# A change to a kernel

A Trainium2 kernel in raw Bass. Each change is traced through the code before it is run; then its result is given, and at the end why.

## The inputs

From the reference program:

~~~python
kernel_name = 'mk_cond_seq_d2_seqx_r4_045e4b'
~~~

The reference program's inputs, by name, type and shape:

~~~text
x: float32 [32, 256, 256]
cond_256: float32 [32, 64]
L0_cond_norm_w: float32 [256, 64]
L0_cond_up_w: float32 [2048, 256]
L0_cond_down_w: float32 [256, 1024]
L1_cond_Wd: float32 [128, 256]
L1_cond_bd: float32 [128]
L1_cond_Wu: float32 [256, 128]
L1_cond_bu: float32 [256]
L1_cond_Wdd: float32 [32768, 64]
L1_cond_bdd: float32 [32768]
L1_cond_Wdu: float32 [32768, 64]
L1_cond_bdu: float32 [32768]
~~~

## The kernel

This version passes the check below. Parts that the changes do not touch are left out, as marked.

~~~python
from contextlib import ExitStack
import concourse.bass as bass
from concourse import mybir
F32 = mybir.dt.float32
F16 = mybir.dt.float16
BF16 = mybir.dt.bfloat16
I32 = mybir.dt.int32
ALU = mybir.AluOpType
ACT = mybir.ActivationFunctionType
AX = mybir.AxisListType
P = 128
B, S, D = 32, 256, 256
C = 64
FF = 1024
BN = 128
TPB = S // P
NT = B * TPB
KD = D // P
JF = FF // P
NC = FF // 512
DELTA_SCALE = 0.1
RMS_EPS = 1e-6
QUANT_EPS = 1e-5
QMAX = 127.0
ROUND = 1.5 * 2.0 ** 23
RSQRT_GUESS = float(0x5F3759DF)
GCH = 16
BCH = 8
CHUNK = GCH * P
NGC = P // GCH
NBK = P // BCH
NGEN = 2 * NGC
GENERATED = 2 * NGEN
POOL_COLS = 1152
POOL_PIECES = 4
U_SCALE = 256.0
W_SCALE = 256.0
C_SCALE = 16.0
A_SCALE = 256.0
XT_SLOTS = 2
XN_SLOTS = 4
QT_SLOTS = 3
AM_SLOTS = 8
# ... lines 44 to 46 left out
AD_SLOTS = 3
OUT_SLOTS = 3
N_BASE = 4
N_SMALL = 2
N_NEWTON = 11
IDLE_FIRST = 9
IDLE_SECOND = 4
LAST_T = NT - 1
LAST_B = B - 1
HALF = FF // 2
ACT_COLS = 3 * P
PIECE = HALF // 2
DOWN = 3
FIRST = 4
CHUNK_STEP = [FIRST + 1 + q for q in range(NGEN)]
def adapter_step(b):
    return max(2 * b + 7, CHUNK_STEP[-1] + 4 + (4 * b + 2) // 3)
ADAPT = [adapter_step(b) for b in range(B)]
def adapter_splits(s):
    return [b for b in range(B) if (min(ADAPT[b] - 2, NT - 4 + b - (B - 4)) if b < LAST_B else NT - 2) == s]
def scales(s):
    return [b for b in range(3, B) if 2 * b - 2 == s]
def downs(s, c):
    late = {(4, 1): [0], (5, 0): [1], (5, 1): [2]}
    return late.get((s, c), [s - DOWN] if c == 0 and s - DOWN >= 3 else [])
def residuals(s):
    return {4: [0], 5: [1]}.get(s, [s - DOWN] if s - DOWN >= 3 else [])
def chunk(s, lag):
    return [q for q in range(NGEN) if CHUNK_STEP[q] + lag == s]
def sequences(s, lead):
    return [b for b in range(B) if ADAPT[b] - lead == s]
def outputs(s):
    return sequences(s, -1)
def split_tiles(s):
    return [t for t in range(NT) if max(ADAPT[t // TPB] - 4 + t % TPB, t + DOWN) == s]
def after(engine, semaphore, count):
    if count > 0:
        engine.wait_ge(semaphore, count)
def build(nc, xT, xn, condT, norm_wT, up_wT, down_wT, WdT, bd, WuT, bu, WddT, bddT, WduT, bduT, out):
    with ExitStack() as ctx:
        def sb(name, shape, dt):
            return ctx.enter_context(nc.sbuf_tensor(name, shape, dt))
        def sem(name):
            return ctx.enter_context(nc.semaphore(name))
# ... lines 91 to 96 left out
        cdiag_hi = sb("cdiag_hi", [P, 2, B], F16)
        cdiag_lo = sb("cdiag_lo", [P, 2, B], F16)
        scaleT = sb("scaleT", [P, KD, B], F32)
        stage = sb("stage", [P, 2, CHUNK], F32)
        wsplit = sb("wsplit", [P, 2, 2, CHUNK], F16)
# ... lines 102 to 105 left out
        base = sb("base", [P, 2, 256], F32)
        adapt = sb("adapt", [P, 2, B, 256], F32)
# ... lines 108 to 130 left out
        bias_raw = x1[:, JF + 1:JF + 3]
# ... lines 132 to 145 left out
        bank = [ctx.enter_context(nc.psum_tensor(f"bank{i}", [P, 512], F32)) for i in range(8)]
# ... lines 147 to 150 left out
        gen_ps = [bank[5], bank[6], bank[7]]
# ... lines 152 to 181 left out
        base_ready = sem("base_ready")
        w_scaled = sem("w_scaled")
        w_hi_p = sem("w_hi_p")
        w_hi_v = sem("w_hi_v")
        w_lo_v = sem("w_lo_v")
        w_lo_p = sem("w_lo_p")
        gen_full = sem("gen_full")
        gen_done = sem("gen_done")
        first_xs_hi = sem("first_xs_hi")
        xs_hi_done = sem("xs_hi_done")
# ... lines 192 to 224 left out
        qT_a_done = sem("qT_a_done")
        qT_v_done = sem("qT_v_done")
        late_x1_hi_done = sem("late_x1_hi_done")
        last_x1_hi_done = sem("last_x1_hi_done")
        late_lo_done = sem("late_lo_done")
        x_turned = sem("x_turned")
        x61T_done = sem("x61T_done")
        x62T_done = sem("x62T_done")
        x63T_hi_done = sem("x63T_hi_done")
        x63T_lo_done = sem("x63T_lo_done")
        stored_last = sem("stored_last")
        mid_done = sem("mid_done")
        o_full = sem("o_full")
        outb_done = sem("outb_done")
        out_done = sem("out_done")
        stored = [sem(f"stored{i}") for i in range(OUT_SLOTS)]
        def u_banks(t, c):
            return (second_val[c], second_gate[c]) if t == 1 else (u_val[c], u_gate[c])
        def gel_of(t, c):
            return second_gel[:, c] if t == 1 else gel[:, c]
        def hid_of(t):
            return early_hid[t - 2] if t in (2, 3) else hid[:, t % 2]
        def up_part(part, c, k):
            return part[:, c, k].rearrange("p v f -> p (v f)")
        def slot_count(n, slots):
            return 16 * (n // slots + 1)
        def ad_views(b, w):
            src = adapt[:, w, b, :].rearrange("p (x h m) -> p h x m", h=2, x=NBK)
            hi, lo = (part[:, w].rearrange("p (h x m) -> p h x m", h=2, x=NBK) for part in ad_parts(b))
            return src, hi, lo
        def ad_parts(b):
            if b >= B - 2:
                return late_ad_hi[:, b - B + 2], late_ad_lo[:, b - B + 2]
            return ad_hi[:, b % AD_SLOTS], ad_lo[:, b % AD_SLOTS]
        def mids(b):
            return (late_mid, late_mid_hi, late_mid_lo) if b in (B - 3, LAST_B) else (mid[:], mid_hi[:], mid_lo[:])
        block = ctx.enter_context(nc.Block())
        @block.sync
        def _(sp):
            def load_x(b):
                after(sp, xs_done, b - XT_SLOTS + 1)
                sp.dma_start(xT_s[:, b % XT_SLOTS], xT[b]).then_inc(ld_xT[b % XT_SLOTS], 16)
                after(sp, x1_done, (b - XN_SLOTS + 1) * TPB)
                sp.dma_start(xn_s[:, b % XN_SLOTS], xn[b]).then_inc(ld_xn[b % XN_SLOTS], 16)
            def load_chunk(q):
                after(sp, w_lo_v, q - 1)
                after(sp, w_lo_p, q - 1)
                src, at = (WddT, q) if q < NGC else (WduT, q - NGC)
                sp.dma_start(stage[:, q % 2, :], src[:, at * CHUNK:(at + 1) * CHUNK]).then_inc(ld_stage[q % 2], 16)
            def transpose_q(t):
                sp.wait_ge(qn_done, t + 1)
                after(sp, y_full, t - QT_SLOTS + 1)
                sp.sem_inc(turn)
                sp.dma_start(qT[:, t % QT_SLOTS], qn[:, t % 2], transpose=True).then_inc(qT_done[t % QT_SLOTS], 16)
            def transpose_x1(t):
                if t < LAST_T - 4:
                    sp.wait_ge(x1_lo_done, t + 1)
                else:
                    sp.wait_ge(late_lo_done, t - LAST_T + 5)
                after(sp, mid_full, t // TPB - X1T_SLOTS + 1)
                sp.sem_inc(turn)
                sp.dma_start(x1T[:, t // TPB % X1T_SLOTS, :, t % TPB], x1n[:, t % X1N_SLOTS].rearrange("p h d -> p (h d)"),
                             transpose=True).then_inc(x1T_done[t % X1N_SLOTS], 16)
            def store(b):
                sp.wait_ge(out_done, b + 1)
                sp.dma_start(out[b], out_s[:, b % OUT_SLOTS]).then_inc(stored[b % OUT_SLOTS], 16)
            def store_last_first():
                sp.wait_ge(out_done, B)
                sp.dma_start(out[LAST_B, :, 0], late_out[:, 0]).then_inc(stored_last, 16)
# ... lines 294 to 300 left out
            for i in range(2):
                part = slice(i * JF * D // 2, (i + 1) * JF * D // 2)
                sp.dma_start(raw_down[:, part], down_wT[:, part]).then_inc(ld_down[i], 16)
            load_x(2)
            for i, (w, b) in enumerate(((WdT, bddT), (WuT, bduT))):
                sp.dma_start(base[:, i, :], w).then_inc(ld_base, 16)
                sp.dma_start(bias_raw[:, i], b).then_inc(ld_base, 16)
            load_chunk(0)
            sp.dma_start(bd_col[:], bd).then_inc(ld_small, 16)
            sp.dma_start(bu_row[:], bu.to_broadcast([P, D])).then_inc(ld_small, 16)
            load_chunk(1)
            load_x(3)
            for s in range(NT):
# ... lines 314 to 317 left out
                for b in sequences(s, -2):
                    store(b)
                if s % TPB == 0 and 3 < s // TPB + 2 < B:
                    load_x(s // TPB + 2)
                for q in chunk(s, -2):
# ... lines 323 to 329 left out
            for i in range(OUT_SLOTS):
                sp.wait_ge(stored[i], 16 * len(range(i, B - 2, OUT_SLOTS)))
            sp.wait_ge(stored_last, 16 * (TPB + 1))
        @block.gpsimd
        def _(pool):
            nc.gpsimd.memset(threehalf[:], 1.5).then_inc(const_ready, 1)
            nc.gpsimd.memset(zero[:], 0.0).then_inc(const_ready, 1)
            nc.gpsimd.memset(cdiag_hi[:], 0.0).then_inc(const_ready, 1)
            nc.gpsimd.memset(cdiag_lo[:], 0.0).then_inc(const_ready, 1)
            nc.gpsimd.memset(ones[:], 1.0).then_inc(const_ready, 1)
            def low_part(q):
                pool.wait_ge(w_hi_p, q + 1)
                piece = POOL_COLS // POOL_PIECES
                for i in range(POOL_PIECES):
                    cols = slice(CHUNK - POOL_COLS + i * piece, CHUNK - POOL_COLS + (i + 1) * piece)
                    ins = nc.gpsimd.tensor_tensor(wsplit[:, q % 2, 1, cols], stage[:, q % 2, cols],
                                                  wsplit[:, q % 2, 0, cols], ALU.subtract)
                ins.then_inc(w_lo_p, 1)
            def rsqrt(b):
                nh, y, tmp = nwt[:, 1], nwt[:, 2], nwt[:, 3]
                pool.wait_ge(guess_done, b * 2 + 2)
                for n in range(3):
                    at = (b - 1) * N_NEWTON + 4 * n
                    if n:
                        pool.wait_ge(newton, at)
                    nc.gpsimd.tensor_tensor(tmp, y, y, ALU.mult).then_inc(newton, 1)
                    pool.wait_ge(newton, at + 1)
                    nc.gpsimd.tensor_tensor(tmp, tmp, nh, ALU.mult).then_inc(newton, 1)
                    pool.wait_ge(newton, at + 2)
                    nc.gpsimd.tensor_tensor(tmp, tmp, threehalf[:], ALU.add).then_inc(newton, 1)
                    pool.wait_ge(newton, at + 3)
                    if n < 2:
                        nc.gpsimd.tensor_tensor(y, y, tmp, ALU.mult).then_inc(newton, 1)
                    else:
                        after(pool, hid_done, (b - XN_SLOTS + 1) * TPB * NC)
                        nc.gpsimd.tensor_tensor(rms[:, b % XN_SLOTS], y, tmp, ALU.mult).then_inc(rms_done, 1)
            def dequantization(t):
                if t == 0:
                    pool.wait_ge(tern_ready, 1)
                pool.wait_ge(amax127_done, t + 1)
                a = amax[:, t % AM_SLOTS]
                nc.gpsimd.tensor_tensor(a[:, 3:4], a[:, 1:2], wsum[:, 1:2], ALU.mult).then_inc(deq_done, 1)
            def adapter_low(b):
                pool.wait_ge(ad_hi_done, b * 2 + 2)
                for w in range(2):
                    src, hi, lo = ad_views(b, w)
                    ins = nc.gpsimd.tensor_tensor(lo, src, hi, ALU.subtract)
                ins.then_inc(ad_done, 1)
            def identity():
                pool.wait_ge(const_ready, 5)
                for out_i in (ident, ident_b[:]):
                    nc.gpsimd.affine_select(out_i, ones[:], [[-1, P]], ALU.is_equal, 0.0, base=0, channel_multiplier=1
                                            ).then_inc(ident_ready, 1)
            def residual_low(t):
                if t < LAST_T - 2:
                    pool.wait_ge(x1_hi_done, t + 1)
                else:
                    pool.wait_ge(late_x1_hi_done, t - LAST_T + 3)
                parts = x1n[:, t % X1N_SLOTS]
                nc.gpsimd.tensor_tensor(parts[:, 1], x1[:, t % X1_SLOTS], parts[:, 0], ALU.subtract
                                        ).then_inc(late_lo_done, 1)
            def output_bias_last(i):
                pool.wait_ge(x1_done, LAST_T + i)
                nc.gpsimd.tensor_tensor(late_out[:, i], x1[:, (LAST_T - 1 + i) % X1_SLOTS], bu_row[:], ALU.add
                                        ).then_inc(outb_done, 1)
            def output_bias(b):
                if b == 0:
                    pool.wait_ge(ld_small, 16 * N_SMALL)
                pool.wait_ge(x1_done, b * TPB + TPB)
                after(pool, stored[b % OUT_SLOTS], 16 * (b // OUT_SLOTS))
                for i in range(TPB):
                    nc.gpsimd.tensor_tensor(out_s[:, b % OUT_SLOTS, i], x1[:, (b * TPB + i) % X1_SLOTS], bu_row[:], ALU.add
                                            ).then_inc(outb_done, 1)
            def output_bias_tile(b, i):
                pool.wait_ge(x1_done, b * TPB + i + 1)
                pool.wait_ge(stored[b % OUT_SLOTS], 16 * (b // OUT_SLOTS))
                nc.gpsimd.tensor_tensor(out_s[:, b % OUT_SLOTS, i], x1[:, (b * TPB + i) % X1_SLOTS], bu_row[:], ALU.add
                                        ).then_inc(outb_done, 1)
            def base_sum():
                pool.wait_ge(ld_base, 16 * N_BASE)
                nc.gpsimd.tensor_scalar(bias_raw, bias_raw, DELTA_SCALE, None, ALU.mult).then_inc(base_ready, 1)
                pool.wait_ge(base_ready, 1)
                nc.gpsimd.tensor_tensor(base[:], base[:], bias_raw, ALU.add).then_inc(base_ready, 1)
                pool.wait_ge(base_ready, 2)
                nc.gpsimd.tensor_scalar(base[:], base[:], A_SCALE, None, ALU.mult).then_inc(base_ready, 1)
            def split_cond():
                pool.wait_ge(ld_cond, 16 * 2)
                pool.wait_ge(ld_cond_again, 16)
                nc.gpsimd.tensor_scalar(cond16[:], cond2[:], C_SCALE, None, ALU.mult).then_inc(cond16_ready, 1)
                pool.wait_ge(const_ready, 4)
                pool.wait_ge(cond16_ready, 1)
                for half in range(2):
                    rows = slice(half * C, (half + 1) * C)
                    nc.gpsimd.tensor_scalar(cdiag_hi[rows, half], cond16[rows], 1.0, None, ALU.mult
                                            ).then_inc(cdiag_ready, 1)
                pool.wait_ge(cdiag_ready, 2)
                for half in range(2):
                    rows = slice(half * C, (half + 1) * C)
                    nc.gpsimd.tensor_tensor(cdiag_lo[rows, half], cond16[rows], cdiag_hi[rows, half], ALU.subtract
                                            ).then_inc(cdiag_ready, 1)
                pool.wait_ge(cdiag_ready, 4)
            def middle_low(b):
                pool.wait_ge(relu_done, b * 2 + 2)
                whole, hi, lo = mids(b)
                nc.gpsimd.tensor_tensor(lo, whole, hi, ALU.subtract).then_inc(mid_done, 1)
            split_cond()
            rsqrt(1)
            rsqrt(2)
            for t in range(FIRST - 2):
                dequantization(t)
            for s in range(FIRST, NT):
                for b in sequences(s, -1):
# ... lines 442 to 451 left out
                if s == LAST_T - 1:
                    residual_low(LAST_T - 4)
                for b in adapter_splits(s):
                    adapter_low(b)
                if s == NT - 4:
                    identity()
            output_bias(B - 3)
            dequantization(LAST_T - 1)
            residual_low(LAST_T - 3)
            middle_low(B - 4)
            dequantization(LAST_T)
            residual_low(LAST_T - 2)
            output_bias_tile(B - 2, 1)
            middle_low(B - 3)
            residual_low(LAST_T - 1)
            output_bias_tile(B - 2, 0)
            output_bias_last(0)
            output_bias_last(1)
            middle_low(B - 2)
        @block.scalar
        def _(act):
            def high_part(q):
                act.wait_ge(ld_stage[q % 2], slot_count(q, 2))
                after(act, gen_full, 2 * q - 2)
                first, rest = slice(CHUNK - POOL_COLS, CHUNK), slice(0, CHUNK - POOL_COLS)
                nc.scalar.activation(stage[:, q % 2, first], stage[:, q % 2, first], ACT.Copy, scale=W_SCALE
                                     ).then_inc(w_scaled, 1)
                nc.scalar.activation(wsplit[:, q % 2, 0, rest], stage[:, q % 2, rest], ACT.Copy, scale=W_SCALE
                                     ).then_inc(w_hi_v, 1)
                act.wait_ge(w_scaled, q + 1)
                nc.scalar.copy(wsplit[:, q % 2, 0, first], stage[:, q % 2, first]).then_inc(w_hi_p, 1)
            def scaled_high(b):
                act.wait_ge(scale_ready, 1)
                act.wait_ge(ld_xT[b % XT_SLOTS], slot_count(b, XT_SLOTS))
                after(act, u_full, (b - 1) * TPB * NC)
                for k in range(KD):
                    nc.scalar.activation(xs_hi[:, b % 2, k], xT_s[:, b % XT_SLOTS, k], ACT.Copy,
                                         scale=scaleT[:, k, b:b + 1]).then_inc(xs_hi_done, 1)
            def squares(b):
                after(act, sq_done, b * TPB)
                act.wait_ge(ld_xn[b % XN_SLOTS], slot_count(b, XN_SLOTS))
                after(act, ms_done, b - XN_SLOTS + 1)
                for i in range(TPB):
                    nc.scalar.activation(sq_junk[:, i], xn_s[:, b % XN_SLOTS, i], ACT.Square,
                                         accum_out=ssum[:, b % XN_SLOTS, i:i + 1]).then_inc(sq_done, 1)
            def gelu(t, c):
                if c == 0 and t % TPB == 0:
                    act.wait_ge(rms_done, t // TPB + 1)
                held = 0 if t == 2 else t - 1
                if t != 1:
                    after(act, hid_done, held * NC + c + 1)
                act.wait_ge(u_full, (c * TPB + t if t < TPB else t * NC + c) + 1)
                nc.scalar.activation(gel_of(t, c), u_banks(t, c)[1][:], ACT.Gelu,
                                     scale=rms[:, t // TPB % XN_SLOTS, t % TPB:t % TPB + 1]).then_inc(gelu_done, 1)
            def gelu_piece(i):
                after(act, hid_done, LAST_T * NC)
                act.wait_ge(u_full, LAST_T * NC + 2 + i)
                nc.scalar.activation(gel[:, 1, i * PIECE:(i + 1) * PIECE], piece_gate[i][:, 0:PIECE], ACT.Gelu,
                                     scale=rms[:, LAST_B % XN_SLOTS, LAST_T % TPB:LAST_T % TPB + 1]).then_inc(gelu_done, 1)
            def quantize(t):
                act.wait_ge(qscale_done, t + 1)
                part = hid_of(t)[:, 0:ACT_COLS] if t == LAST_T else hid_of(t)
                nc.scalar.activation(part, part, ACT.Copy, bias=ROUND,
                                     scale=amax[:, t % AM_SLOTS, 2:3]).then_inc(q_done, 1)
            def quantized(t):
                act.wait_ge(q_done, t + 1)
                if t >= 2:
                    act.wait_ge(qT_done[(t - 2) % QT_SLOTS], slot_count(t - 2, QT_SLOTS))
                cols = slice(0, ACT_COLS if t == LAST_T else FF)
                nc.scalar.activation(qn[:, t % 2, cols], hid_of(t)[:, cols], ACT.Copy, bias=-ROUND).then_inc(qn_done, 1)
            def residual_high(t):
                act.wait_ge(x1_done, t + 1)
                if t >= X1N_SLOTS:
                    act.wait_ge(x1T_done[t % X1N_SLOTS], slot_count(t - X1N_SLOTS, X1N_SLOTS))
                nc.scalar.copy(x1n[:, t % X1N_SLOTS, 0], x1[:, t % X1_SLOTS]).then_inc(x1_hi_done, 1)
            def qT_evacuate():
                act.wait_ge(y_full, LAST_T - QT_SLOTS + 1)
                for i in range(2):
                    act.wait_ge(q_turned, 2 * i + 2)
                    nc.scalar.copy(qT[:, LAST_T % QT_SLOTS, 2 * i:2 * i + 2].rearrange("p f q -> p (f q)"),
                                   qT_ps[i][:, 0:2 * P]).then_inc(qT_a_done, 1)
            def x61_evacuate():
                act.wait_ge(mid_full, B - 2 - X1T_SLOTS + 1)
                act.wait_ge(x_turned, 1)
                nc.scalar.copy(x1T[:, (B - 2) % X1T_SLOTS, :, 1], x61_ps[:].rearrange("p (c q) -> p c q", q=P)
                               ).then_inc(x61T_done, 1)
            def residual_high_last():
                act.wait_ge(x1_done, LAST_T + 1)
                act.wait_ge(x1T_done[LAST_T % X1N_SLOTS], slot_count(LAST_T - X1N_SLOTS, X1N_SLOTS))
                nc.scalar.copy(x1n[:, LAST_T % X1N_SLOTS, 0], x1[:, LAST_T % X1_SLOTS]).then_inc(last_x1_hi_done, 1)
            def x63_evacuate():
                act.wait_ge(mid_full, LAST_B - X1T_SLOTS + 1)
                act.wait_ge(x_turned, 3)
                nc.scalar.copy(x1T[:, LAST_B % X1T_SLOTS, 0:KD, 1],
                               x63_hi_ps[:, 0:KD * P].rearrange("p (c q) -> p c q", q=P)).then_inc(x63T_hi_done, 1)
                act.wait_ge(x_turned, 4)
                nc.scalar.copy(x1T[:, LAST_B % X1T_SLOTS, KD:2 * KD, 1],
                               x63_lo_ps[:, 0:KD * P].rearrange("p (c q) -> p c q", q=P)).then_inc(x63T_lo_done, 1)
            def relu_last():
                act.wait_ge(mid_done, B - 2)
                act.wait_ge(o_full, B - 2)
                for i in range(TPB):
                    cols = slice(i * P, (i + 1) * P)
                    act.wait_ge(mid_full, LAST_B + 1 + i)
                    nc.scalar.activation(late_mid[:, cols], last_mid_ps[i][:, 0:P], ACT.Relu, bias=bd_col[:, 0:1],
                                         scale=1.0 / A_SCALE).then_inc(relu_done, 1)
            def relu(b):
                if b == 0:
# ... lines 560 to 567 left out
                for dst in mids(b)[0:2]:
                    nc.scalar.activation(dst, mid_ps[:, 0:S], ACT.Relu, bias=bd_col[:, 0:1],
                                         scale=1.0 / A_SCALE).then_inc(relu_done, 1)
            act.dma_start(normw, norm_wT).then_inc(ld_cond, 16)
            act.dma_start(cond2[C:2 * C, :], condT).then_inc(ld_cond_again, 16)
            act.wait_ge(const_ready, 2)
            nc.scalar.activation(warm[:], zero[:], ACT.Gelu)
            def absolute_sum(i):
                part = slice(i * JF * D // 2, (i + 1) * JF * D // 2)
                act.wait_ge(ld_down[i], 16)
                nc.scalar.activation(tern[:].rearrange("p j d -> p (j d)")[:, part], raw_down[:, part], ACT.Abs,
                                     accum_out=wsum[:, 3 * i:3 * i + 1]).then_inc(absum_ready, 1)
# ... lines 580 to 604 left out
            for s in range(FIRST, NT):
# ... lines 606 to 620 left out
                for q in chunk(s, 0):
                    high_part(q)
                if s % TPB == 0 and 1 < s // TPB + 1 < B:
                    scaled_high(s // TPB + 1)
                for b in scales(s + 1):
# ... lines 626 to 634 left out
            residual_high_last()
            relu(B - 2)
            x63_evacuate()
            relu_last()
            act.wait_ge(out_done, B - 1)
            act.dma_start(out[B - 2], out_s[:, (B - 2) % OUT_SLOTS]).then_inc(stored_last, 16)
            act.wait_ge(out_done, B + 1)
            act.dma_start(out[LAST_B, :, 1], late_out[:, 1]).then_inc(stored_last, 16)
        @block.vector
        def _(dve):
            dve.wait_ge(scale_full, 1)
            nc.vector.tensor_scalar(scaleT[:], mid_ps[:, 0:KD * B].rearrange("p (k b) -> p k b", k=KD),
                                    1.0, None, ALU.add).then_inc(scale_ready, 1)
            def first_scaled_high():
                dve.wait_ge(scale_ready, 1)
                dve.wait_ge(ld_xT[0], 16)
                for k in range(KD):
                    nc.vector.tensor_scalar(xs_hi[:, 0, k], xT_s[:, 0, k], scaleT[:, k, 0:1], None, ALU.mult
                                            ).then_inc(first_xs_hi, 1)
            def low_part(q):
                cols = slice(0, CHUNK - POOL_COLS)
                dve.wait_ge(w_hi_v, q + 1)
                nc.vector.scalar_tensor_tensor(out=wsplit[:, q % 2, 1, cols], in0=stage[:, q % 2, cols], scalar=W_SCALE,
                                               in1=wsplit[:, q % 2, 0, cols], op0=ALU.mult, op1=ALU.subtract
                                               ).then_inc(w_lo_v, 1)
            def evacuate(q, n):
                w = q // NGC
                at = (q % NGC * 2 + n) * 2 * BCH
                if q == 0:
                    dve.wait_ge(base_ready, 3)
                dve.wait_ge(gen_full, 2 * q + n + 1)
                nc.vector.scalar_tensor_tensor(
                    out=adapt[:, w, :, at:at + 2 * BCH].rearrange("p b m -> p m b"),
                    in0=gen_ps[(2 * q + n) % 3][:].rearrange("p (m b) -> p m b", b=B),
                    scalar=DELTA_SCALE * A_SCALE / (W_SCALE * C_SCALE),
                    in1=base[:, w, at:at + 2 * BCH].unsqueeze(2).to_broadcast([P, 2 * BCH, B]),
                    op0=ALU.mult, op1=ALU.add).then_inc(gen_done, 1)
            def ternary_first():
                dve.wait_ge(absum_full, 1)
                nc.vector.tensor_scalar(wsum[:, 1:2], sum_ps, 1.0 / (D * FF), QUANT_EPS, ALU.mult, ALU.max
                                        ).then_inc(tern_ready, 1)
                dve.wait_ge(tern_ready, 1)
                nc.vector.reciprocal(wsum[:, 2:3], wsum[:, 1:2]).then_inc(tern_ready, 1)
                dve.wait_ge(tern_ready, 2)
                nc.vector.tensor_scalar(raw_down, raw_down, wsum[:, 2:3], ROUND, ALU.mult, ALU.add
                                        ).then_inc(tern_ready, 1)
            def ternary_second():
                dve.wait_ge(tern_ready, 3)
                nc.vector.tensor_scalar(raw_down, raw_down, ROUND + 1.0, ROUND - 1.0, ALU.min, ALU.max
                                        ).then_inc(tern_ready, 1)
            def ternary_third():
                dve.wait_ge(tern_ready, 4)
                nc.vector.tensor_scalar(tern[:].rearrange("p j d -> p (j d)"), raw_down, ROUND, None,
                                        ALU.subtract).then_inc(tern_ready, 1)
            def scaled_low(b):
                if b == 0:
                    dve.wait_ge(first_xs_hi, KD)
                else:
                    dve.wait_ge(xs_hi_done, b * KD)
                for k in range(KD):
                    ins = nc.vector.scalar_tensor_tensor(
                        out=xs_lo[:, b % 2, k], in0=xT_s[:, b % XT_SLOTS, k], scalar=scaleT[:, k, b:b + 1],
                        in1=xs_hi[:, b % 2, k], op0=ALU.mult, op1=ALU.subtract)
                ins.then_inc(xs_done, 1)
            def rsqrt_guess(b):
                dve.wait_ge(sq_done, b * TPB + TPB)
                after(dve, rms_done, b)
                nc.vector.tensor_scalar(nwt[:, 0], ssum[:, b % XN_SLOTS], U_SCALE ** 2 / D, RMS_EPS * U_SCALE ** 2,
                                        ALU.mult, ALU.add).then_inc(ms_done, 1)
                dve.wait_ge(ms_done, b + 1)
                nc.vector.tensor_scalar(nwt[:, 2].bitcast(I32), nwt[:, 0].bitcast(I32), -0.5, RSQRT_GUESS,
                                        ALU.mult, ALU.add).then_inc(guess_done, 1)
                nc.vector.tensor_scalar(nwt[:, 1], nwt[:, 0], -0.5, None, ALU.mult).then_inc(guess_done, 1)
            def gate(t, c):
                dve.wait_ge(gelu_done, t * NC + c + 1)
                if c == 0 and t >= 4:
                    after(dve, qn_done, t - 1 if t >= 6 else t - 3)
                nc.vector.scalar_tensor_tensor(
                    out=hid_of(t)[:, c * 512:(c + 1) * 512], in0=u_banks(t, c)[0][:],
                    scalar=rms[:, t // TPB % XN_SLOTS, t % TPB:t % TPB + 1], in1=gel_of(t, c),
                    op0=ALU.mult, op1=ALU.mult).then_inc(hid_done, 1)
            def quant_scale(t):
                a = amax[:, t % AM_SLOTS]
                dve.wait_ge(hid_done, t * NC + NC)
                nc.vector.tensor_reduce(a[:, 0:1], hid_of(t), AX.X, ALU.max, apply_absolute_value=True
                                        ).then_inc(amax_done, 1)
                dve.wait_ge(amax_done, t + 1)
                nc.vector.tensor_scalar(a[:, 1:2], a[:, 0:1], QUANT_EPS, 1.0 / QMAX, ALU.max, ALU.mult
                                        ).then_inc(amax127_done, 1)
                dve.wait_ge(amax127_done, t + 1)
                nc.vector.reciprocal(a[:, 2:3], a[:, 1:2]).then_inc(qscale_done, 1)
            def gate_piece(i):
                dve.wait_ge(gelu_done, LAST_T * NC + 2 + i)
                cols = slice(HALF + i * PIECE, HALF + (i + 1) * PIECE)
                nc.vector.scalar_tensor_tensor(
                    out=hid[:, LAST_T % 2, cols], in0=piece_val[i][:, 0:PIECE],
                    scalar=rms[:, LAST_B % XN_SLOTS, LAST_T % TPB:LAST_T % TPB + 1], in1=gel[:, 1, i * PIECE:(i + 1) * PIECE],
                    op0=ALU.mult, op1=ALU.mult).then_inc(hid_done, 1)
            def maximum_second():
                cols = slice(HALF, HALF + PIECE)
                a = amax[:, LAST_T % AM_SLOTS]
                dve.wait_ge(hid_done, LAST_T * NC + 2)
                dve.wait_ge(amax_done, LAST_T + 2)
                nc.vector.tensor_reduce(a[:, 1:2], hid[:, LAST_T % 2, cols], AX.X, ALU.max, apply_absolute_value=True
                                        ).then_inc(amax_done, 1)
                dve.wait_ge(amax_done, LAST_T + 3)
                nc.vector.tensor_tensor(a[:, 0:1], a[:, 0:1], a[:, 1:2], ALU.max).then_inc(amax_done, 1)
            def maximum_first():
                dve.wait_ge(hid_done, LAST_T * NC + 1)
                a = amax[:, LAST_T % AM_SLOTS]
                nc.vector.tensor_reduce(a[:, 0:1], hid[:, LAST_T % 2, 0:HALF], AX.X, ALU.max, apply_absolute_value=True
                                        ).then_inc(amax_done, 1)
                dve.wait_ge(amax_done, LAST_T + 1)
                nc.vector.tensor_scalar(a[:, 0:1], a[:, 0:1], QUANT_EPS, None, ALU.max).then_inc(amax_done, 1)
            def quantize_last():
                slot = LAST_T % 2
# ... lines 751 to 766 left out
            def residual_high(t):
                dve.wait_ge(x1_done, t + 1)
                dve.wait_ge(x1T_done[t % X1N_SLOTS], slot_count(t - X1N_SLOTS, X1N_SLOTS))
                nc.vector.tensor_copy(x1n[:, t % X1N_SLOTS, 0], x1[:, t % X1_SLOTS]).then_inc(late_x1_hi_done, 1)
            def qT_evacuate():
                dve.wait_ge(y_full, LAST_T - QT_SLOTS + 1)
                for i in range(2):
                    dve.wait_ge(q_turned, 2 * i + 1)
                    nc.vector.tensor_copy(qT[:, LAST_T % QT_SLOTS, 4 + 2 * i:6 + 2 * i].rearrange("p f q -> p (f q)"),
                                          qT_ps[2 + i][:, 0:2 * P]).then_inc(qT_v_done, 1)
            def x62_evacuate():
                dve.wait_ge(mid_full, LAST_B - X1T_SLOTS + 1)
                dve.wait_ge(x_turned, 2)
                nc.vector.tensor_copy(x1T[:, LAST_B % X1T_SLOTS, :, 0], x62_ps[:].rearrange("p (c q) -> p c q", q=P)
                                      ).then_inc(x62T_done, 1)
            def split_last():
                dve.wait_ge(o_full, B - 2)
                for i in range(TPB):
                    cols = slice(i * P, (i + 1) * P)
                    dve.wait_ge(relu_done, LAST_B * 2 + 1 + i)
                    nc.vector.tensor_copy(late_mid_hi[:, cols], late_mid[:, cols]).then_inc(last_mid_hi_done, 1)
                    dve.wait_ge(last_mid_hi_done, i + 1)
                    nc.vector.tensor_tensor(late_mid_lo[:, cols], late_mid[:, cols], late_mid_hi[:, cols], ALU.subtract
                                            ).then_inc(last_mid_done, 1)
            def total_last():
                for i in range(TPB):
                    dve.wait_ge(o_full, LAST_B + 1 + i)
                    dve.wait_ge(outb_done, LAST_B * TPB + i + 1)
                    nc.vector.scalar_tensor_tensor(out=late_out[:, i], in0=last_out_ps[i][:, 0:D], scalar=1.0 / A_SCALE,
                                                   in1=late_out[:, i], op0=ALU.mult, op1=ALU.add).then_inc(out_done, 1)
            def residual(t):
                dve.wait_ge(y_full, t + 1)
                dve.wait_ge(deq_done, t + 1)
                after(dve, outb_done, t - X1_SLOTS + 1)
                after(dve, x1_lo_done, t - X1_SLOTS + 1)
                nc.vector.scalar_tensor_tensor(
                    out=x1[:, t % X1_SLOTS], in0=(late_y_ps if t == LAST_T - 1 else y_ps)[:, 0:D], scalar=amax[:, t % AM_SLOTS, 3:4],
                    in1=xn_s[:, t // TPB % XN_SLOTS, t % TPB], op0=ALU.mult, op1=ALU.add).then_inc(x1_done, 1)
            def residual_low(t):
                if t < LAST_T:
                    dve.wait_ge(x1_hi_done, t + 1)
                else:
                    dve.wait_ge(last_x1_hi_done, 1)
                parts = x1n[:, t % X1N_SLOTS]
                nc.vector.tensor_tensor(parts[:, 1], x1[:, t % X1_SLOTS], parts[:, 0], ALU.subtract
                                        ).then_inc(x1_lo_done, 1)
            def adapter_high(b):
                if b < B - 2:
                    after(dve, o_full, b - AD_SLOTS + 1)
                if b == 0:
                    dve.wait_ge(gen_done, GENERATED)
                for w in range(2):
                    src, hi, _ = ad_views(b, w)
                    nc.vector.tensor_scalar(hi, src, 1.0, None, ALU.mult).then_inc(ad_hi_done, 1)
            def total(b):
                dve.wait_ge(o_full, b + 1)
                dve.wait_ge(outb_done, b * TPB + TPB)
                o = out_s[:, b % OUT_SLOTS].rearrange("p t d -> p (t d)")
                nc.vector.scalar_tensor_tensor(out=o, in0=out_ps[b % 2][:], scalar=1.0 / A_SCALE,
                                               in1=o, op0=ALU.mult, op1=ALU.add).then_inc(out_done, 1)
            def rsqrt_first():
                nh, y, tmp = nwt[:, 1], nwt[:, 2], nwt[:, 3]
# ... lines 829 to 918 left out
        def _(pe):
            def idle(n):
                for _ in range(n):
                    nc.tensor.matmul(out_ps[0][:, 0:P], ones[:], ones[:], start=True, stop=True)
# ... lines 923 to 944 left out
            def up_first_end(t, c):
                cols = slice(t * P, (t + 1) * P)
                for k in range(KD):
                    if t == 0:
                        pe.wait_ge(up_ready, c * KD + k + 1)
                    for v, dst in enumerate(u_banks(t, c)):
                        ins = nc.tensor.matmul(dst[:], xs_hi[:, 0, k, cols], up_lo[:, c, k, v, :],
                                               start=False, stop=(k == KD - 1))
                ins.then_inc(u_full, 1)
            def up(t, c):
# ... lines 955 to 960 left out
                for k in range(KD):
                    passes = ((xs_hi, up_hi), (xs_hi, up_lo), (xs_lo, up_hi))
                    for n, (a, w) in enumerate(passes):
                        if t % TPB == 0 and c == 0 and k == 0 and a is xs_lo:
                            pe.wait_ge(xs_done, t // TPB + 1)
                        for v, dst in enumerate(u_banks(t, c)):
                            ins = nc.tensor.matmul(dst[:], a[:, t // TPB % 2, k, cols], w[:, c, k, v, :],
                                                   start=(k == 0 and n == 0), stop=(k == KD - 1 and n == 2))
                ins.then_inc(u_full, 1)
            def down(t):
                if t == 0:
                    pe.wait_ge(tern_ready, 5)
                pe.wait_ge(qT_done[t % QT_SLOTS], slot_count(t, QT_SLOTS))
                if t < LAST_T - 1:
                    after(pe, x1_done, t)
                else:
                    pe.wait_ge(out_done, B - 4)
                for f in range(JF):
                    ins = nc.tensor.matmul((late_y_ps if t == LAST_T - 1 else y_ps)[:, 0:D], qT[:, t % QT_SLOTS, f], tern[:, f],
                                           start=(f == 0), stop=(f == JF - 1))
                ins.then_inc(y_full, 1)
            def up_last(i):
                pe.wait_ge(gelu_done, LAST_T * NC + i)
                pe.wait_ge(hid_done, LAST_T * NC + i)
                cols = slice(LAST_T % TPB * P, (LAST_T % TPB + 1) * P)
                for k in range(KD):
                    for n, (a, w) in enumerate(((xs_hi, up_hi), (xs_hi, up_lo), (xs_lo, up_hi))):
                        for v, dst in enumerate((piece_val[i], piece_gate[i])):
                            ins = nc.tensor.matmul(dst[:, 0:PIECE], a[:, LAST_B % 2, k, cols],
                                                   w[:, 1, k, v, i * PIECE:(i + 1) * PIECE],
                                                   start=(k == 0 and n == 0), stop=(k == KD - 1 and n == 2))
                ins.then_inc(u_full, 1)
            def q_transpose():
                pe.wait_ge(ident_ready, 2)
                pe.wait_ge(hid_done, LAST_T * NC + 3)
                pe.wait_ge(last_qn_done, 1)
                for n, pair in enumerate((2, 0, 3, 1)):
                    if n == 1:
                        pe.wait_ge(qn_done, NT)
                    for j in range(2):
                        f = 2 * pair + j
                        ins = nc.tensor.matmul(qT_ps[pair][:, j * P:(j + 1) * P], qn[:, LAST_T % 2, f * P:(f + 1) * P],
                                               ident_b[:], start=True, stop=True)
                    ins.then_inc(q_turned, 1)
            def down_last():
                pe.wait_ge(x1_done, LAST_T - 1)
                order = ((2, qT_v_done, 1), (0, qT_a_done, 1), (3, qT_v_done, 2), (1, qT_a_done, 2))
                for n, (pair, arrived, count) in enumerate(order):
                    pe.wait_ge(arrived, count)
                    if n == 2:
                        pe.wait_ge(late_lo_done, 3)
                        x_transpose(LAST_T - 2, x61_ps, (0, 1))
                    for j in range(2):
                        f = 2 * pair + j
                        ins = nc.tensor.matmul(y_ps[:, 0:D], qT[:, LAST_T % QT_SLOTS, f], tern[:, f],
                                               start=(n == 0 and j == 0), stop=(n == 3 and j == 1))
                ins.then_inc(y_full, 1)
            def x_transpose(t, dst, parts):
                for c, part in enumerate(parts):
                    for k in range(KD):
                        at = (c * KD + k) * P
                        ins = nc.tensor.matmul(dst[:, at:at + P], x1n[:, t % X1N_SLOTS, part, k * P:(k + 1) * P], ident,
                                               start=True, stop=True)
                ins.then_inc(x_turned, 1)
            def generate(q):
                if q == 0:
                    pe.wait_ge(cdiag_ready, 4)
                pe.wait_ge(w_lo_v, q + 1)
                pe.wait_ge(w_lo_p, q + 1)
                for n in range(2):
                    after(pe, gen_done, 2 * q + n - 2)
                    for m in range(BCH):
                        dst = gen_ps[(2 * q + n) % 3][:].rearrange("p (h m b) -> p m h b", h=2, m=BCH)[:, m]
                        cols = slice((n * BCH + m) * P, (n * BCH + m + 1) * P)
                        passes = ((0, cdiag_hi), (0, cdiag_lo), (1, cdiag_hi))
                        for k, (part, moving) in enumerate(passes):
                            ins = nc.tensor.matmul(dst, wsplit[:, q % 2, part, cols], moving[:],
                                                   start=(k == 0), stop=(k == len(passes) - 1))
                    ins.then_inc(gen_full, 1)
            def middle(b):
                for i in range(TPB):
                    t = b * TPB + i
                    if t == LAST_T - 2:
                        pe.wait_ge(x61T_done, 1)
                    else:
                        pe.wait_ge(x1T_done[t % X1N_SLOTS], slot_count(t, X1N_SLOTS))
                pe.wait_ge(ad_done, b + 1)
                after(pe, relu_done, b * 2)
                for k in range(KD):
                    hi, lo = ad_parts(b)
                    passes = ((hi, 0), (hi, 1), (lo, 0))
                    for n, (w, part) in enumerate(passes):
                        x1k = x1T[:, b % X1T_SLOTS, part * KD + k].rearrange("p t q -> p (t q)")
                        ins = nc.tensor.matmul(mid_ps[:, 0:S], w[:, 0, k * P:(k + 1) * P], x1k,
                                               start=(k == 0 and n == 0), stop=(k == KD - 1 and n == 2))
                ins.then_inc(mid_full, 1)
            def output(b):
                pe.wait_ge(mid_done, b + 1)
                after(pe, out_done, b - 1)
                if b == B - 3:
                    pe.wait_ge(x1_done, LAST_T)
                (_, m_hi, m_lo), (w_hi, w_lo) = mids(b), ad_parts(b)
                for i in range(TPB):
                    passes = ((m_hi, w_hi), (m_hi, w_lo), (m_lo, w_hi))
                    for n, (a, w) in enumerate(passes):
                        ins = nc.tensor.matmul(out_ps[b % 2][:, i * D:(i + 1) * D], a[:, i * P:(i + 1) * P],
                                               w[:, 1], start=(n == 0), stop=(n == 2))
                ins.then_inc(o_full, 1)
            def middle_last(i):
                hi, lo = ad_parts(LAST_B)
                pe.wait_ge(ad_done, LAST_B + 1)
                if i == 1:
                    pe.wait_ge(x61T_done, 1)
                    pe.wait_ge(x63T_hi_done, 1)
                else:
                    pe.wait_ge(x62T_done, 1)
                for n, (w, part) in enumerate(((hi, 0), (lo, 0), (hi, 1))):
                    if i == 1 and n == 2:
                        pe.wait_ge(x63T_lo_done, 1)
                    for k in range(KD):
                        ins = nc.tensor.matmul(last_mid_ps[i][:, 0:P], w[:, 0, k * P:(k + 1) * P],
                                               x1T[:, LAST_B % X1T_SLOTS, part * KD + k, i],
                                               start=(k == 0 and n == 0), stop=(k == KD - 1 and n == 2))
                ins.then_inc(mid_full, 1)
            def output_last():
                w_hi, w_lo = ad_parts(LAST_B)
                for i in range(TPB):
                    pe.wait_ge(last_mid_done, i + 1)
                    passes = ((late_mid_hi, w_hi), (late_mid_hi, w_lo), (late_mid_lo, w_hi))
                    for n, (a, w) in enumerate(passes):
                        ins = nc.tensor.matmul(last_out_ps[i][:, 0:D], a[:, i * P:(i + 1) * P], w[:, 1],
                                               start=(n == 0), stop=(n == 2))
                    ins.then_inc(o_full, 1)
            for s in range(NT):
# ... lines 1095 to 1104 left out
                if s == 2:
                    pe.wait_ge(hid_done, NC + 1)
                    pe.wait_ge(absum_ready, 2)
                    nc.tensor.matmul(sum_ps, ones[:], wsum[:, 0:1], start=True, stop=False)
                    nc.tensor.matmul(sum_ps, ones[:], wsum[:, 3:4], start=False, stop=True).then_inc(absum_full, 1)
                for t in downs(s, 0):
                    down(t)
# ... lines 1112 to 1142 left out
def kernel(x, cond_256, L0_cond_norm_w, L0_cond_up_w, L0_cond_down_w, L1_cond_Wd, L1_cond_bd, L1_cond_Wu,
# ... lines 1144 to 1166 left out
    args = [nc.dram_tensor(f"in_{n}", a.shape, F32, kind="ExternalInput").ap() for n, a in arrays.items()]
    args.append(nc.dram_tensor("out_0", (B, P, TPB, D), F32, kind="ExternalOutput").ap())
# ... lines 1169 to 1172 left out
~~~

## The check

Each version is built for the chip and then run in the instruction-level simulator with its race detector on. The run must end, and the outputs must be finite and agree with the reference within bounds. A version can fail by a data race, a semaphore race, a deadlock, NaN or inf, wrong values, a read of memory that it has not written, or a refusal by the build. The simulator fills memory that was never written with NaN and refuses most reads of bytes that still belong to an earlier tile.

## Change 1, to the kernel above

~~~diff
--- before.py
+++ after.py
@@ -249,9 +249,8 @@
         def slot_count(n, slots):
             return 16 * (n // slots + 1)
         def ad_views(b, w):
-            src = adapt[:, w, b, :].rearrange("p (x h m) -> p h x m", h=2, x=NBK)
-            hi, lo = (part[:, w].rearrange("p (h x m) -> p h x m", h=2, x=NBK) for part in ad_parts(b))
-            return src, hi, lo
+            hi, lo = (part[:, w] for part in ad_parts(b))
+            return adapt[:, w, b, :], hi, lo
         def ad_parts(b):
             if b >= B - 2:
                 return late_ad_hi[:, b - B + 2], late_ad_lo[:, b - B + 2]
@@ -409,9 +408,13 @@
                 pool.wait_ge(ld_base, 16 * N_BASE)
                 nc.gpsimd.tensor_scalar(bias_raw, bias_raw, DELTA_SCALE, None, ALU.mult).then_inc(base_ready, 1)
                 pool.wait_ge(base_ready, 1)
-                nc.gpsimd.tensor_tensor(base[:], base[:], bias_raw, ALU.add).then_inc(base_ready, 1)
+                nc.gpsimd.tensor_tensor(bias_raw, base[:], bias_raw, ALU.add).then_inc(base_ready, 1)
                 pool.wait_ge(base_ready, 2)
-                nc.gpsimd.tensor_scalar(base[:], base[:], A_SCALE, None, ALU.mult).then_inc(base_ready, 1)
+                for w in range(2):
+                    nc.gpsimd.tensor_scalar(
+                        base[:, w].rearrange("p (h x m) -> p h x m", h=2, m=BCH),
+                        bias_raw[:, w].rearrange("p (x h m) -> p h x m", h=2, m=BCH),
+                        A_SCALE, None, ALU.mult).then_inc(base_ready, 1)
             def split_cond():
                 pool.wait_ge(ld_cond, 16 * 2)
                 pool.wait_ge(ld_cond_again, 16)
@@ -476,10 +479,10 @@
                 first, rest = slice(CHUNK - POOL_COLS, CHUNK), slice(0, CHUNK - POOL_COLS)
                 nc.scalar.activation(stage[:, q % 2, first], stage[:, q % 2, first], ACT.Copy, scale=W_SCALE
                                      ).then_inc(w_scaled, 1)
+                act.wait_ge(w_scaled, q + 1)
+                nc.scalar.copy(wsplit[:, q % 2, 0, first], stage[:, q % 2, first]).then_inc(w_hi_p, 1)
                 nc.scalar.activation(wsplit[:, q % 2, 0, rest], stage[:, q % 2, rest], ACT.Copy, scale=W_SCALE
                                      ).then_inc(w_hi_v, 1)
-                act.wait_ge(w_scaled, q + 1)
-                nc.scalar.copy(wsplit[:, q % 2, 0, first], stage[:, q % 2, first]).then_inc(w_hi_p, 1)
             def scaled_high(b):
                 act.wait_ge(scale_ready, 1)
                 act.wait_ge(ld_xT[b % XT_SLOTS], slot_count(b, XT_SLOTS))
@@ -659,15 +662,15 @@
                                                ).then_inc(w_lo_v, 1)
             def evacuate(q, n):
                 w = q // NGC
-                at = (q % NGC * 2 + n) * 2 * BCH
+                at = n * P + q % NGC * GCH
                 if q == 0:
-                    dve.wait_ge(base_ready, 3)
-                dve.wait_ge(gen_full, 2 * q + n + 1)
+                    dve.wait_ge(base_ready, 4)
+                dve.wait_ge(gen_full, 2 * q + 2)
                 nc.vector.scalar_tensor_tensor(
-                    out=adapt[:, w, :, at:at + 2 * BCH].rearrange("p b m -> p m b"),
+                    out=adapt[:, w, :, at:at + GCH].rearrange("p b m -> p m b"),
                     in0=gen_ps[(2 * q + n) % 3][:].rearrange("p (m b) -> p m b", b=B),
                     scalar=DELTA_SCALE * A_SCALE / (W_SCALE * C_SCALE),
-                    in1=base[:, w, at:at + 2 * BCH].unsqueeze(2).to_broadcast([P, 2 * BCH, B]),
+                    in1=base[:, w, at:at + GCH].unsqueeze(2).to_broadcast([P, GCH, B]),
                     op0=ALU.mult, op1=ALU.add).then_inc(gen_done, 1)
             def ternary_first():
                 dve.wait_ge(absum_full, 1)
@@ -1027,16 +1030,18 @@
                     pe.wait_ge(cdiag_ready, 4)
                 pe.wait_ge(w_lo_v, q + 1)
                 pe.wait_ge(w_lo_p, q + 1)
-                for n in range(2):
-                    after(pe, gen_done, 2 * q + n - 2)
-                    for m in range(BCH):
-                        dst = gen_ps[(2 * q + n) % 3][:].rearrange("p (h m b) -> p m h b", h=2, m=BCH)[:, m]
-                        cols = slice((n * BCH + m) * P, (n * BCH + m + 1) * P)
-                        passes = ((0, cdiag_hi), (0, cdiag_lo), (1, cdiag_hi))
-                        for k, (part, moving) in enumerate(passes):
-                            ins = nc.tensor.matmul(dst, wsplit[:, q % 2, part, cols], moving[:],
+                after(pe, gen_done, 2 * q - 1)
+                for m in range(GCH):
+                    cols = slice(m * P, (m + 1) * P)
+                    passes = ((0, cdiag_hi), (0, cdiag_lo), (1, cdiag_hi))
+                    for k, (part, moving) in enumerate(passes):
+                        for half in range(2):
+                            rows = slice(half * C, (half + 1) * C)
+                            ins = nc.tensor.matmul(gen_ps[(2 * q + half) % 3][:, m * B:(m + 1) * B],
+                                                   wsplit[rows, q % 2, part, cols], moving[rows, half],
                                                    start=(k == 0), stop=(k == len(passes) - 1))
-                    ins.then_inc(gen_full, 1)
+                            if m == GCH - 1 and k == len(passes) - 1:
+                                ins.then_inc(gen_full, 1)
             def middle(b):
                 for i in range(TPB):
                     t = b * TPB + i
~~~

### Trace

1. Inventory of the hunks.
- `ad_views`: drops the (x h m) to (h x m) rearranges; touches `adapt`, `ad_hi`, `ad_lo`, `late_ad_*` for `adapter_high` and `adapter_low`.
- `base_sum`: the sum lands in `bias_raw`; two scaled writes go back into `base` permuted; `base_ready` now ends at 4.
- `high_part`: the `wsplit` copy of `first` moves ahead of the `rest` activation; `w_hi_p` and `w_hi_v` swap order.
- `evacuate`: `at` becomes `n * P + q % NGC * GCH`, base wait 4, `gen_full` wait `2 * q + 2`.
- `generate`: 64-row matmuls per half, into two of banks 5, 6, 7; one `gen_done` wait; `gen_full` incremented inside the loop.

2. Does the column permutation stay consistent? Formerly pass n of chunk q put half h, column m at `(2q+n)*16 + h*8 + m`, and `ad_views` with x=2q+n sent it to `h*128 + x*8 + m`. That equals h*128 + 16q + (8n+m). The new matmul index m runs 0..15 and equals the old 8n+m, because cols were `(n * BCH + m) * P` and are now `m * P`. The new `at` is half*128 + 16*(q%8). Trips: q=0, half 0 gives 0..15; q=5, half 1 gives 208..223; q=7, half 1 gives 240..255; q=8 restarts with w=1. All 256 columns of each w are written once, at the position the consumers formerly received.

3. Are PSUM contents in the order `evacuate` reads? It views the bank as "p (m b)" with b=32. The matmul writes `m*B:(m+1)*B`, so 16*32 = 512 fp32, exactly one bank. `out` is [P,16,32] and `in1` is [P,GCH,B] = [P,16,32]. The shapes agree.

4. Is the base in the same order? `bias_raw[:, w]` viewed (x h m) with h=2, m=8 gives x=16; the target is (h x m), also 16. The element for (h,x,m) moves from 16x+8h+m to 128h+8x+m, the same map as step 2. Both views are [128,2,16,8] with partitions from dim 0; the removed views used that same rank on GpSimd and were accepted there. A_SCALE multiplies the sum once, as before.

5. Who orders the GpSimd steps? The first op increments to 1, the sum waits 1 and reads both tensors, then `wait_ge(base_ready, 2)` precedes both scaled writes. Without that wait the Trainium skill's GPSIMD page warns that consecutive Pool instructions are no barrier between cores; with it the read of `base` has ended before `base` is overwritten. The in-place sum writes the same element addresses it reads. The two final ops touch disjoint w, so no wait is needed between them.

6. `bias_raw` is `x1[:, 9:11]` and is now read until the end. Can `residual` overwrite it early? `residuals(s)` gives t=s-3, so t=9 occurs at s=12, on DVE. Chunk 0 is at step 5, and its evacuation waits `base_ready` 4, which counts both final reads. The printed DVE loop body is left out, so the exact call step of `evacuate(0, 0)` is unseen; the wait count itself is complete (1+1+2=4).

7. `high_part`: are inputs still ready? The in-place scaling increments `w_scaled`; `act.wait_ge(w_scaled, q + 1)` still precedes the copy. `rest` is columns 0..895 and `first` 896..2047, disjoint. Pool waits `w_hi_p` q+1 and DVE waits `w_hi_v` q+1. `load_chunk(q)` waits both low semaphores at q-1, meaning chunk q-2 is finished by both readers, each of which itself waited for ACT. Slot reuse of `wsplit` waits `gen_full` 2q-2 at the head, i.e. chunks 0..q-2 with two increments each. That closes it.

8. `generate` accumulation: for one m and one half, k=0 starts, k=1 and k=2 add, into the half's own bank. The other half's matmuls interleave in another bank. Does a start in m=1 hurt m=0? It clears bits, not data, by the PSUM page of the Trainium skill, and m=0 received its three passes already. Old numbers summed 128 rows with a block-diagonal moving operand whose off-blocks were zero, so 64 rows give the same sum.

9. Do two row tiles meet in one bank? The PSUM page warns that different row tiles must not write one bank together. Half 0 uses rows 0..63, half 1 rows 64..127. Banks: q=0 gives 0,1; q=1 gives 2,0; q=2 gives 1,2; q=15 (30,31) gives 0,1. Within one q they differ. At q=1, half 1 takes bank index 0, formerly half 0's, but `after(pe, gen_done, 1)` means index 0 was evacuated, hence its matmuls completed.

10. `gen_done` count in general: the later index 2q+1 reuses index 2q-2, requiring 2q-1 evacuations; the wait is 2q-1. For q=0 it is -1 and skipped, as no bank has a prior generation. While DVE still reads index 2q-1, its bank (2q-1)%3 equals (2q+2)%3, which is neither (2q)%3 nor (2q+1)%3. No engine collision.

11. `gen_full`: increments only at m=15, k=2, once per half, so 2q+2 after chunk q; total 32. `evacuate(q, 0)` waits 2q+2, correct because half 0's last write comes near the end and both are counted. GENERATED=32 and `gen_done` is unchanged.

12. Could the later wake-up deadlock? `generate(q)` needs `evacuate(q-1,0)`, which needs generate(q-1) whole. The old second pass needed `gen_done` 2q-1 too, and nothing sat between the passes on PE. The new edges point to earlier chunks only. No cycle appears.

13. Operand legality: `wsplit[rows, ...]` and `moving[rows, half]` start at the same partition, 0 or 64, a permitted row position by the TensorE page; output starts at partition 0. Both are fp16, [64,128] and [64,32]. `cdiag_*[rows, half]` is exactly what `split_cond` writes, covered by `cdiag_ready` 4.

14. Adapter split: `adapt[:, w, b, :]` and `part[:, w]` are [128,256], equal shapes; `ad_hi_done` and `ad_done` counts are unchanged.

15. Weighing: no fault follows from the printed lines. The riskiest new access is half 1's row-tile write into a bank last used by half 0, closed by `after(pe, gen_done, 2 * q - 1)`. The remaining doubt is the unseen DVE order for `bias_raw`. The forecast is a pass.

Verdict before the run: it passes the check (chance of passing: 90 in 100).

### Result

The version passed the check. It also gave the right result on a Trainium2 chip.

## Why change 1 passed

A near version failed with a data race:

~~~text
PsumBankConflict: PSUM bank conflict (core 0): PE WRITE(bank5) and the earlier PE WRITE(bank5) both use PSUM bank 5, partitions 0-31, and nothing orders them: the earlier instruction is PE instruction #218 and engine PE is only synchronized with PE instructions through #185. PSUM collision: two Tensor Engine matmuls from different row tiles (stationary operands at SBUF partitions 0 and 64, tiling mode 64x128) write the same PSUM bank quadrant (partitions 0-127 and 0-127) without ordering. The PE array runs different row tiles of one tiling mode concurrently; on trn2 this is NRT error 1004 (PSUM_COLLISION) at 4 or more fp32 columns per matmul and silently wrong sums at 1-2 columns.
[cut]
~~~

From that version to this one:

~~~diff
--- before.py
+++ after.py
@@ -250,7 +250,6 @@
             return 16 * (n // slots + 1)
         def ad_views(b, w):
-            src = adapt[:, w, b, :].rearrange("p (x h m) -> p h x m", h=2, x=NBK)
-            hi, lo = (part[:, w].rearrange("p (h x m) -> p h x m", h=2, x=NBK) for part in ad_parts(b))
-            return src, hi, lo
+            hi, lo = (part[:, w] for part in ad_parts(b))
+            return adapt[:, w, b, :], hi, lo
         def ad_parts(b):
             if b >= B - 2:
@@ -410,7 +409,11 @@
                 nc.gpsimd.tensor_scalar(bias_raw, bias_raw, DELTA_SCALE, None, ALU.mult).then_inc(base_ready, 1)
                 pool.wait_ge(base_ready, 1)
-                nc.gpsimd.tensor_tensor(base[:], base[:], bias_raw, ALU.add).then_inc(base_ready, 1)
+                nc.gpsimd.tensor_tensor(bias_raw, base[:], bias_raw, ALU.add).then_inc(base_ready, 1)
                 pool.wait_ge(base_ready, 2)
-                nc.gpsimd.tensor_scalar(base[:], base[:], A_SCALE, None, ALU.mult).then_inc(base_ready, 1)
+                for w in range(2):
+                    nc.gpsimd.tensor_scalar(
+                        base[:, w].rearrange("p (h x m) -> p h x m", h=2, m=BCH),
+                        bias_raw[:, w].rearrange("p (x h m) -> p h x m", h=2, m=BCH),
+                        A_SCALE, None, ALU.mult).then_inc(base_ready, 1)
             def split_cond():
                 pool.wait_ge(ld_cond, 16 * 2)
@@ -660,13 +663,13 @@
             def evacuate(q, n):
                 w = q // NGC
-                at = (q % NGC * 2 + n) * 2 * BCH
+                at = n * P + q % NGC * GCH
                 if q == 0:
-                    dve.wait_ge(base_ready, 3)
-                dve.wait_ge(gen_full, 2 * q + n + 1)
+                    dve.wait_ge(base_ready, 4)
+                dve.wait_ge(gen_full, 2 * q + 2)
                 nc.vector.scalar_tensor_tensor(
-                    out=adapt[:, w, :, at:at + 2 * BCH].rearrange("p b m -> p m b"),
+                    out=adapt[:, w, :, at:at + GCH].rearrange("p b m -> p m b"),
                     in0=gen_ps[(2 * q + n) % 3][:].rearrange("p (m b) -> p m b", b=B),
                     scalar=DELTA_SCALE * A_SCALE / (W_SCALE * C_SCALE),
-                    in1=base[:, w, at:at + 2 * BCH].unsqueeze(2).to_broadcast([P, 2 * BCH, B]),
+                    in1=base[:, w, at:at + GCH].unsqueeze(2).to_broadcast([P, GCH, B]),
                     op0=ALU.mult, op1=ALU.add).then_inc(gen_done, 1)
             def ternary_first():
@@ -1028,16 +1031,16 @@
                 pe.wait_ge(w_lo_v, q + 1)
                 pe.wait_ge(w_lo_p, q + 1)
-                for n in range(2):
-                    after(pe, gen_done, 2 * q + n - 2)
-                    for m in range(BCH):
-                        dst = gen_ps[(2 * q + n) % 3][:].rearrange("p (h m b) -> p m h b", h=2, m=BCH)[:, m]
-                        cols = slice((n * BCH + m) * P, (n * BCH + m + 1) * P)
-                        passes = ((0, cdiag_hi), (0, cdiag_lo), (1, cdiag_hi))
-                        for k, (part, moving) in enumerate(passes):
-                            for h in range(2):
-                                rows = slice(h * C, (h + 1) * C)
-                                ins = nc.tensor.matmul(dst[:, h], wsplit[rows, q % 2, part, cols], moving[rows, h],
-                                                       start=(k == 0), stop=(k == len(passes) - 1))
-                    ins.then_inc(gen_full, 1)
+                after(pe, gen_done, 2 * q - 1)
+                for m in range(GCH):
+                    cols = slice(m * P, (m + 1) * P)
+                    passes = ((0, cdiag_hi), (0, cdiag_lo), (1, cdiag_hi))
+                    for k, (part, moving) in enumerate(passes):
+                        for half in range(2):
+                            rows = slice(half * C, (half + 1) * C)
+                            ins = nc.tensor.matmul(gen_ps[(2 * q + half) % 3][:, m * B:(m + 1) * B],
+                                                   wsplit[rows, q % 2, part, cols], moving[rows, half],
+                                                   start=(k == 0), stop=(k == len(passes) - 1))
+                            if m == GCH - 1 and k == len(passes) - 1:
+                                ins.then_inc(gen_full, 1)
             def middle(b):
                 for i in range(TPB):
~~~

The dangerous place is `generate`. A 64-row stationary operand makes two row tiles, partitions 0 and 64, and the PSUM page says different row tiles may not access one bank at the same time, leaving the ordering to software.

The near version already had the 64-row split, but wrote both halves to `dst[:, h]`, two column ranges of the one bank `gen_ps[(2 * q + n) % 3]`. Its message names exactly that: two PE writes to bank 5, stationary operands at partitions 0 and 64, nothing ordering them.

Here `gen_ps[(2 * q + half) % 3]` gives each half its own bank within a chunk. Across chunks a bank can change row tile: at q=1 half 1 takes index 0, which half 0 used at q=0. `after(pe, gen_done, 2 * q - 1)` orders that through DVE: index 2q-2 has been evacuated, and that evacuation, of chunk q-1, itself waited for `gen_full` at 2q (`2 * q + 2` with its own q), so its matmuls had completed.

The new layout puts each half's 16 columns at `n * P + q % NGC * GCH`, so `base` is permuted in `base_sum` and `ad_views` drops its rearrange. The original kernel used all 128 rows per matmul, so it had no row tiles here.

The trace in hindsight. Steps 9 and 10 decided it: separate banks within a chunk, and the `gen_done` wait before a bank changes row tile. The permutation, the counts of 4 and 32 and the bank indices recount correctly. One sentence of step 12 is too broad: the new edges do not all point to earlier chunks, since `evacuate(q, 0)` now waits for `gen_full` at `2 * q + 2`, which includes the second half of its own chunk. No cycle follows, because `generate(q)` waits for evacuations only up to `evacuate(q-1, 0)`. Step 6 rested partly on left-out lines, the DVE loop that places `evacuate` against `residual`; the printed wait for 4 stands in `evacuate`, and `residual` itself carries no `base_ready` wait. The pass settles for the simulator that `bias_raw` is not overwritten too early, and the chip gave the right result. Step 12 was also partly open, since the PE loop is not fully printed; the pass closes the deadlock doubt.

To carry over. When a matmul is split into row tiles of one tiling mode, check that the tiles write different PSUM banks or different quadrants, and that a bank quadrant passing from one row tile to another is separated by a wait that proves the earlier matmuls completed, or by an explicit drain.
